# A change to a kernel

A Trainium2 kernel in raw Bass. Each change is traced through the code before it is run; then its result is given, and at the end why.

## The inputs

From the reference program:

~~~python
kernel_name = 'mk_rec_standalone_d1_rec_r8_e2b2ad'
_drawn_inputs = setup_inputs
def setup_inputs(seed: int=0):
    np.random.seed(seed)
    _w = jnp.asarray
    def _rec_inputs():
        import jax
        import jax.numpy as jnp
        _rk = jax.random.key(seed)
        r_query = -0.00154741 + 1.00114 * jax.random.normal(jax.random.fold_in(_rk, 1), (1024, 128), jnp.float32)
        r_keys = -0.00010897 + 0.999902 * jax.random.normal(jax.random.fold_in(_rk, 2), (1024, 200, 128), jnp.float32)
        r_mask = jax.random.randint(jax.random.fold_in(_rk, 3), (1024, 200), 0, 2, jnp.int32)
        return (r_query, r_keys, r_mask)
    r_query, r_keys, r_mask = _rec_inputs()
    def _L0_rec_setup():
        import jax, jax.numpy as jnp
        import numpy as np
        B, N, D = (256, 200, 128)
        H1, H2 = (256, 128)
        key = jax.random.key(seed)
        ks = jax.random.split(key, 6)
        query = jax.random.normal(ks[0], (B, D), dtype=jnp.float32)
        keys = jax.random.normal(ks[1], (B, N, D), dtype=jnp.float32)
        mask = jax.random.randint(ks[2], (B, N), 0, 2, dtype=jnp.int32)
        W1 = jax.random.normal(ks[3], (4 * D, H1), dtype=jnp.float32) / np.sqrt(4 * D)
        b1 = jnp.zeros((H1,), dtype=jnp.float32)
        W2 = jax.random.normal(ks[4], (H1, H2), dtype=jnp.float32) / np.sqrt(H1)
        b2 = jnp.zeros((H2,), dtype=jnp.float32)
        W3 = jax.random.normal(ks[5], (H2, 1), dtype=jnp.float32) / np.sqrt(H2)
        b3 = jnp.zeros((1,), dtype=jnp.float32)
        return {'query': query, 'keys': keys, 'mask': mask, 'W1': W1, 'b1': b1, 'W2': W2, 'b2': b2, 'W3': W3, 'b3': b3}
    _L0_rec_all = _L0_rec_setup()
    _L0_rec_in = {k: v for k, v in _L0_rec_all.items() if k in ('W1', 'b1', 'W2', 'b2', 'W3', 'b3')}
    del _L0_rec_all
    return {'r_query': r_query, 'r_keys': r_keys, 'r_mask': r_mask, 'L0_rec_W1': _L0_rec_in['W1'], 'L0_rec_b1': _L0_rec_in['b1'], 'L0_rec_W2': _L0_rec_in['W2'], 'L0_rec_b2': _L0_rec_in['b2'], 'L0_rec_W3': _L0_rec_in['W3'], 'L0_rec_b3': _L0_rec_in['b3']}
def setup_inputs(seed=0):
    import zlib
    import numpy as np
    out = dict(_drawn_inputs(seed))
    spreads = {'L0_rec_b1': (0.0, 0.1), 'L0_rec_b2': (0.0, 0.1)}
    factors = {}
    for name, (base, spread) in spreads.items():
        noise = np.random.default_rng([zlib.crc32(name.encode()), seed]).standard_normal(out[name].shape)
        drawn = base * np.exp(spread * noise) if base else spread * noise
        out[name] = jnp.asarray(drawn.astype(out[name].dtype))
    for name, factor in factors.items():
        out[name] = (out[name] * factor).astype(out[name].dtype)
    return out
~~~

## The kernel

This version passes the check below. Lines that stand in the diff are not repeated here, as marked.

~~~python
from contextlib import ExitStack
import concourse.bass as bass
from concourse import mybir
F32 = mybir.dt.float32
F32R = mybir.dt.float32r
I32 = mybir.dt.int32
ALU = mybir.AluOpType
ACT = mybir.ActivationFunctionType
AX_X = mybir.AxisListType.X
P = 128
MASKED_SCORE = -10000.0
LEAST_DENOMINATOR = 1e-12
PAIRS = 16
# ... lines 14 to 41 stand in the diff
    W = 2 * N_KEYS
    N_PAIRS = n_users // 2
    N_GROUPS = N_PAIRS // PAIRS
    GROUP_USERS = 2 * PAIRS
    N_ROUNDS = N_PAIRS // ROUND
# ... lines 47 to 53 stand in the diff
        def psum(name, shape):
            return ctx.enter_context(nc.psum_tensor(name, shape, F32))
        def sem(name):
# ... lines 57 to 92 stand in the diff
        kept_scores = sb("kept_scores", [P, W])
        masked_scores = sb("masked_scores", [P, 2, N_KEYS])
        exps = sb("exps", [P, 2, N_KEYS])
        kept_exps = sb("kept_exps", [P, 2, N_KEYS])
        top = sb("top", [P, 2])
        minus_top = sb("minus_top", [P, 2])
        exp_sum = sb("exp_sum", [P, 2])
# ... lines 100 to 124 stand in the diff
        hidden1_done = sem("hidden1_done")
        high1_done = sem("high1_done")
# ... lines 127 to 133 stand in the diff
        keep_done = sem("keep_done")
        fill_done = sem("fill_done")
        scores_read = sem("scores_read")
# ... lines 137 to 143 stand in the diff
            if not isinstance(value, int) or value > 0:
                eng.wait_ge(semaphore, value)
        def rounds(eng, body, lag_in_tail):
            body(0, ROUND, lambda t, lag: t >= lag)
            with eng.Fori(1, N_ROUNDS) as r:
                body(r, ROUND, lambda t, lag: True)
            if lag_in_tail:
                body(N_ROUNDS, lag_in_tail, lambda t, lag: t < lag)
        def starts_group(t, lag):
# ... lines 153 to 166 stand in the diff
                             keys_t[bass.ds(chunk, 1)].rearrange("o p n -> (o p) n")).then_inc(keys_loaded[c], 16)
# ... lines 168 to 191 stand in the diff
                    before = group - GROUPS_PER_ROUND
                    sp.wait_ge(hidden1_done, (before + 1) * PAIRS)
                    sp.wait_ge(weights_ready, (before + 1) * PAIRS)
                    load_users(group, g)
                    sp.wait_ge(keep_done, before + 1)
                    load_mask(group, g)
                    for n in range(CHUNKS_PER_GROUP):
                        c = g * CHUNKS_PER_GROUP + n
                        sp.wait_ge(pooled_done, before * PAIRS + (n + 1) * CHUNK)
                        load_keys(r * CHUNKS_PER_ROUND + c, c)
                    store(before, g)
            for g in range(GROUPS_PER_ROUND):
                group = N_GROUPS - GROUPS_PER_ROUND + g
                sp.wait_ge(pooled_done, (group + 1) * PAIRS)
                store(group, g)
            for g in range(GROUPS_PER_ROUND):
                sp.wait_ge(out_stored[g], 16 * N_ROUNDS)
# ... lines 209 to 223 stand in the diff
                    if active(t, LAG_SPLIT1):
                        low1(first + (t - LAG_SPLIT1), t)
            def low1(pair, t):
                b = (t - LAG_SPLIT1) % HIDDEN1_BUFS
                pool.wait_ge(high1_done, pair + 1)
                wait(pool, layer2_done, pair - HIDDEN1_BUFS + 1)
                nc.gpsimd.tensor_tensor(hidden1_low[:, b], hidden1[:, b], hidden1_high[:, b].bitcast(F32),
                                        ALU.subtract).then_inc(low1_done, 1)
# ... lines 232 to 252 stand in the diff
                    for s in range(2):
                        user = 2 * at + s
# ... lines 255 to 385 stand in the diff
                if at == 0:
                    wait(dve, out_stored[g], (r + (0 if t >= LAG_POOL else -1)) * 16)
                dve.wait_ge(spread_done, pair + 1)
                wait(dve, pooled_done, pair - 1)
                for s in range(2):
                    user = 2 * at + s
                    last = nc.vector.scalar_tensor_tensor(
                        out=product[:, at % 2, s], in0=keys[:, in_round, s * N_KEYS:(s + 1) * N_KEYS], scalar=1.0,
                        in1=spread_ps[:, s * N_KEYS:(s + 1) * N_KEYS], op0=ALU.mult, op1=ALU.mult,
                        accum_out=pooled[:, g, user:user + 1])
                last.then_inc(pooled_done, 1)
# ... lines 397 to 404 stand in the diff
                    if active(t, LAG_POOL):
                        pool_keys(first + (t - LAG_POOL), t, r)
                    if active(t, LAG_SPLIT1):
                        high1(first + (t - LAG_SPLIT1), t)
                    if active(t, 0):
# ... lines 410 to 427 stand in the diff
                if in_round % CHUNK == 0:
# ... lines 429 to 434 stand in the diff
                                                user_weights[:, b, s, h * P:(h + 1) * P],
                                                keys[:, in_round, s * N_KEYS:(s + 1) * N_KEYS],
# ... lines 437 to 470 stand in the diff
                    if active(t, LAG_LAYER1):
                        layer1(first + (t - LAG_LAYER1), t, r)
                    if active(t, LAG_LAYER2):
# ... lines 474 to 480 stand in the diff
    import numpy as np
    import concourse.bacc as bacc
    from concourse.bass_utils import run_bass_kernel_spmd
    keys = np.asarray(r_keys)
    n_users, n_keys, d = keys.shape
# ... lines 486 to 501 stand in the diff
    nc = bacc.Bacc("TRN2", target_bir_lowering=False, num_devices=1)
    args = [nc.dram_tensor(name, a.shape, mybir.dt.from_np(a.dtype), kind="ExternalInput").ap()
            for name, a in arrays.items()]
    out = nc.dram_tensor("out", (n_users // group_users, d, group_users), F32, kind="ExternalOutput").ap()
    target_attention_kernel(nc, *args, out)
    got = run_bass_kernel_spmd(nc, [arrays], core_ids=[0]).results[0]["out"]
    return np.ascontiguousarray(np.asarray(got).transpose(0, 2, 1)).reshape(n_users, d)
~~~

## The check

Each version is built for the chip and then run in the instruction-level simulator with its race detector on. The run must end, and the outputs must be finite and agree with the reference within bounds. A version can fail by a data race, a semaphore race, a deadlock, NaN or inf, wrong values, a read of memory that it has not written, or a refusal by the build. The simulator fills memory that was never written with NaN and refuses most reads of bytes that still belong to an earlier tile.

## Change 1, to the kernel above

~~~diff
--- before.py
+++ after.py
@@ -14,28 +14,28 @@
 GROUPS_PER_ROUND = 2
 ROUND = PAIRS * GROUPS_PER_ROUND
 CHUNK = 2
-LOW_ROW = 64
+TILE = 32
+TILES = P // TILE
+ROWS = PAIRS // TILES
 LAG_LAYER1 = 2
 LAG_HIDDEN1 = 2
 LAG_SPLIT1 = 3
 LAG_LAYER2 = 5
 LAG_HIDDEN2 = 5
-LAG_HIDDEN2_LOW = 6
-LAG_SCORE = 7
-LAG_TOP = PAIRS + LAG_SCORE
-LAG_EXP = LAG_TOP
-LAG_SUMS = LAG_TOP + 1
-LAG_HIGH_PROBS = LAG_TOP + 2
-LAG_LOW_PROBS = LAG_TOP + 3
-LAG_SPREAD = LAG_TOP + 4
+LAG_SCORE = 6
+LAG_SCORES_READ = PAIRS + LAG_SCORE
+LAG_TOP = LAG_SCORES_READ + 1
+LAG_SUMS = LAG_SCORES_READ + 2
+LAG_PROBS = LAG_SCORES_READ + 3
+LAG_SPREAD = LAG_SCORES_READ + 4
 LAG_POOL = LAG_SPREAD + 1
 WEIGHT_BUFS = 4
 HIDDEN1_BUFS = 4
-HIDDEN2_BUFS = 4
-def target_attention_kernel(nc, keys_t, query_t, mask, w1, b1, w2, b2, w3_column, w3_row, b3, out):
+HIDDEN2_BUFS = 8
+def target_attention_kernel(nc, keys_t, query_t, mask, w1, b1, w2, b2, w3, b3, out):
     n_chunks, _, chunk_columns = keys_t.shape
     n_users = query_t.shape[1]
-    N_KEYS = mask.shape[1] // 2
+    N_KEYS = mask.shape[-1] // 2
     H1 = w1.shape[1]
     H2 = w2.shape[1]
     HALVES = H1 // P
@@ -47,7 +47,9 @@
     CHUNKS_PER_ROUND = ROUND // CHUNK
     CHUNKS_PER_GROUP = PAIRS // CHUNK
     assert H2 == P and chunk_columns == CHUNK * W and n_chunks * CHUNK == N_PAIRS
-    assert N_ROUNDS * ROUND == N_PAIRS and PAIRS <= LOW_ROW
+    assert N_ROUNDS * ROUND == N_PAIRS
+    assert ROUND % HIDDEN1_BUFS == ROUND % HIDDEN2_BUFS == ROUND % WEIGHT_BUFS == PAIRS % TILES == 0
+    assert 2 * ROWS <= TILE
     with ExitStack() as ctx:
         def sb(name, shape, dt=F32):
             return ctx.enter_context(nc.sbuf_tensor(name, shape, dt))
@@ -57,36 +59,27 @@
             return ctx.enter_context(nc.semaphore(name))
         w1_sb = sb("w1_sb", [P, 4, H1])
         bias_weights = sb("bias_weights", [P, H1])
-        key_weights = sb("key_weights", [P, H1])
         w2_sb = sb("w2_sb", [P, HALVES, H2])
-        w2_scaled = sb("w2_scaled", [P, HALVES, H2])
         w2_high = sb("w2_high", [P, HALVES, H2], F32R)
         w2_low = sb("w2_low", [P, HALVES, H2], F32R)
-        w3_bc = sb("w3_bc", [P, H2])
-        w3_bc_negative = sb("w3_bc_negative", [P, H2])
-        w3_bc_size = sb("w3_bc_size", [P, H2])
-        w3_col = sb("w3_col", [P, 1])
-        w3_col_negative = sb("w3_col_negative", [P, 1])
-        w3_col_size = sb("w3_col_size", [P, 1])
-        w3_above = sb("w3_above", [P, 1])
-        w3_below = sb("w3_below", [P, 1])
         b1_sb = sb("b1_sb", [P, HALVES])
         b2_sb = sb("b2_sb", [P, 1])
-        b2_scaled = sb("b2_scaled", [P, 1])
         b3_sb = sb("b3_sb", [P, 1])
-        sign_window = sb("sign_window", [P, PAIRS + P], F32R)
-        selector_f = sb("selector_f", [P, PAIRS, P])
-        selector = sb("selector", [P, PAIRS, P], F32R)
-        per_user = sb("per_user", [P, N_GROUPS, 1 + HALVES, GROUP_USERS])
+        w3_window = sb("w3_window", [P, ROWS + TILE])
+        selector_f = sb("selector_f", [P, ROWS, TILES, P])
+        selector = sb("selector", [P, ROWS, TILES, P], F32R)
+        low_table = sb("low_table", [P, TILES, ROWS])
+        minus_low_row = sb("minus_low_row", [P, 1])
+        all_queries = sb("all_queries", [P, n_users])
+        all_biases = sb("all_biases", [P, N_GROUPS, HALVES, GROUP_USERS])
         keys = sb("keys", [P, ROUND, W])
-        user_cols = sb("user_cols", [P, GROUPS_PER_ROUND, 1 + HALVES, GROUP_USERS])
+        user_queries = sb("user_queries", [P, GROUPS_PER_ROUND, GROUP_USERS])
+        user_biases = sb("user_biases", [P, GROUPS_PER_ROUND, HALVES, GROUP_USERS])
         user_weights = sb("user_weights", [P, WEIGHT_BUFS, 2, H1])
         hidden1 = sb("hidden1", [P, HIDDEN1_BUFS, HALVES, W])
         hidden1_high = sb("hidden1_high", [P, HIDDEN1_BUFS, HALVES, W], F32R)
         hidden1_low = sb("hidden1_low", [P, HIDDEN1_BUFS, HALVES, W], F32R)
         hidden2 = sb("hidden2", [P, HIDDEN2_BUFS, W])
-        hidden2_high = sb("hidden2_high", [P, HIDDEN2_BUFS, W], F32R)
-        hidden2_low = sb("hidden2_low", [P, HIDDEN2_BUFS, W], F32R)
         mask_int = sb("mask_int", [P, GROUPS_PER_ROUND, W], I32)
         keep = sb("keep", [P, GROUPS_PER_ROUND, W])
         fill = sb("fill", [P, GROUPS_PER_ROUND, W])
@@ -100,25 +93,33 @@
         kept_sum = sb("kept_sum", [P, 2])
         denominator = sb("denominator", [P, 2])
         inverse = sb("inverse", [P, 2])
+        values = sb("values", [P, 2, N_KEYS])
+        values_high = sb("values_high", [P, W], F32R)
         probs = sb("probs", [P, GROUPS_PER_ROUND, W], F32R)
         product = sb("product", [P, 2, 2, N_KEYS])
         pooled = sb("pooled", [P, GROUPS_PER_ROUND, GROUP_USERS])
         layer1_ps = psum("layer1_ps", [P, 2, HALVES, 512])
-        layer2_ps = psum("layer2_ps", [P, 2, 512])
+        layer2_ps = psum("layer2_ps", [P, 512])
         score_ps = psum("score_ps", [P, 512])
         spread_ps = psum("spread_ps", [P, 512])
+        key_weights = psum("key_weights", [P, 512])
+        w1_loaded = sem("w1_loaded")
+        queries_all_loaded = sem("queries_all_loaded")
         consts_loaded = sem("consts_loaded")
+        w3_loaded = sem("w3_loaded")
         keys_loaded = [sem(f"keys_loaded{c}") for c in range(CHUNKS_PER_ROUND)]
-        users_loaded = [sem(f"users_loaded{g}") for g in range(GROUPS_PER_ROUND)]
+        queries_loaded = [sem(f"queries_loaded{g}") for g in range(GROUPS_PER_ROUND)]
+        biases_loaded = [sem(f"biases_loaded{g}") for g in range(GROUPS_PER_ROUND)]
         mask_loaded = [sem(f"mask_loaded{g}") for g in range(GROUPS_PER_ROUND)]
         out_stored = [sem(f"out_stored{g}") for g in range(GROUPS_PER_ROUND)]
-        setup_step = sem("setup_step")
+        window_cleared = sem("window_cleared")
         first_weights_ready = sem("first_weights_ready")
         bias_product_done = sem("bias_product_done")
         bias_done = sem("bias_done")
         masks_cleared = sem("masks_cleared")
         selector_step = sem("selector_step")
         selector_ready = sem("selector_ready")
+        w2_high_ready = sem("w2_high_ready")
         consts_ready = sem("consts_ready")
         weights_ready = sem("weights_ready")
         layer1_done = sem("layer1_done")
@@ -127,7 +128,6 @@
         low1_done = sem("low1_done")
         layer2_done = sem("layer2_done")
         hidden2_done = sem("hidden2_done")
-        low2_done = sem("low2_done")
         scores_done = sem("scores_done")
         spread_done = sem("spread_done")
         pooled_done = sem("pooled_done")
@@ -137,7 +137,9 @@
         masked_done = sem("masked_done")
         top_step = sem("top_step")
         exps_done = sem("exps_done")
-        probs_step = sem("probs_step")
+        sums_step = sem("sums_step")
+        values_done = sem("values_done")
+        high_probs_done = sem("high_probs_done")
         probs_done = sem("probs_done")
         block = ctx.enter_context(nc.Block())
         def wait(eng, semaphore, value):
@@ -153,14 +155,24 @@
             return (t - lag) % PAIRS == 0
         def slot(t, lag, n):
             return (t - lag) % n
+        def tile_and_row(at):
+            return at % TILES, at // TILES
+        def scored(r, t, lag, back=0):
+            return r * (ROUND // TILES) + (t - lag - back) // TILES + 1
+        BIAS_PARTS = 2
+        bias_banks = [[layer1_ps[:, 1, h, :] for h in range(HALVES)], [score_ps[:], spread_ps[:]]]
+        part_groups = N_GROUPS // BIAS_PARTS
         @block.sync
         def _(sp):
             def load_users(group, g):
-                sp.dma_start(user_cols[:, g], per_user[:, bass.ds(group, 1)].rearrange("p o a b -> p (o a) b")
-                             ).then_inc(users_loaded[g], 16)
+                sp.dma_start(user_queries[:, g], all_queries[:, bass.ds(group * GROUP_USERS, GROUP_USERS)]
+                             ).then_inc(queries_loaded[g], 16)
+                sp.dma_start(user_biases[:, g], all_biases[:, bass.ds(group, 1)].rearrange("p o a b -> p (o a) b")
+                             ).then_inc(biases_loaded[g], 16)
             def load_mask(group, g):
-                for row in (0, LOW_ROW):
-                    sp.dma_start(mask_int[row:row + PAIRS, g], mask[bass.ds(group * PAIRS, PAIRS), :]
+                for q in range(TILES):
+                    sp.dma_start(mask_int[TILE * q:TILE * q + 2 * ROWS, g],
+                                 mask[bass.ds(group, 1), q].rearrange("o p n -> (o p) n")
                                  ).then_inc(mask_loaded[g], 16)
             def load_keys(chunk, c):
                 sp.dma_start(keys[:, c * CHUNK:(c + 1) * CHUNK].rearrange("p a b -> p (a b)"),
@@ -168,24 +180,18 @@
             def store(group, g):
                 sp.dma_start(out[bass.ds(group, 1)].rearrange("o p n -> (o p) n"), pooled[:, g]
                              ).then_inc(out_stored[g], 16)
-            sp.dma_start(w1_sb[:], w1.rearrange("(a p) h -> p a h", p=P)).then_inc(consts_loaded, 16)
-            sp.dma_start(per_user[:, :, 0, :], query_t.rearrange("p (g u) -> p g u", u=GROUP_USERS)
-                         ).then_inc(consts_loaded, 16)
-            sp.dma_start(b1_sb[:], b1).then_inc(consts_loaded, 16)
-            sp.dma_start(w2_sb[:], w2.rearrange("(a p) h -> p a h", p=P)).then_inc(consts_loaded, 16)
-            sp.dma_start(w3_bc[:], w3_row.to_broadcast([P, H2])).then_inc(consts_loaded, 16)
-            sp.dma_start(w3_col[:], w3_column).then_inc(consts_loaded, 16)
-            sp.dma_start(b2_sb[:], b2).then_inc(consts_loaded, 16)
-            sp.dma_start(b3_sb[:], b3.to_broadcast([P, 1])).then_inc(consts_loaded, 16)
-            load_keys(0, 0)
-            sp.wait_ge(bias_done, 2 * HALVES)
+            sp.dma_start(w1_sb[:], w1.rearrange("(a p) h -> p a h", p=P)).then_inc(w1_loaded, 16)
+            sp.dma_start(all_queries[:], query_t).then_inc(queries_all_loaded, 16)
+            for c in range(CHUNKS_PER_GROUP):
+                load_keys(c, c)
             sp.wait_ge(masks_cleared, 1)
-            for g in range(GROUPS_PER_ROUND):
+            load_mask(0, 0)
+            for c in range(CHUNKS_PER_GROUP, CHUNKS_PER_ROUND):
+                load_keys(c, c)
+            load_mask(1, 1)
+            sp.wait_ge(bias_done, BIAS_PARTS * HALVES)
+            for g in range(1, GROUPS_PER_ROUND):
                 load_users(g, g)
-                load_mask(g, g)
-                for c in range(g * CHUNKS_PER_GROUP, (g + 1) * CHUNKS_PER_GROUP):
-                    if c:
-                        load_keys(c, c)
             with sp.Fori(1, N_ROUNDS) as r:
                 for g in range(GROUPS_PER_ROUND):
                     group = r * GROUPS_PER_ROUND + g
@@ -209,15 +215,17 @@
         @block.gpsimd
         def _(pool):
             nc.gpsimd.memset(mask_int[:], 0).then_inc(masks_cleared, 1)
-            nc.gpsimd.memset(selector_f[:], 0.0).then_inc(selector_step, 1)
+            nc.gpsimd.memset(selector_f[:], 0.0)
+            nc.gpsimd.memset(low_table[:], 0.0).then_inc(selector_step, 1)
             pool.wait_ge(selector_step, 1)
+            rows = [[-1, ROWS], [-TILE, TILES], [0, P]]
+            nc.gpsimd.affine_select(out=low_table[:], in_=low_table[:], compare_op=ALU.not_equal, fill=-1.0,
+                                    base=-ROWS, pattern=[[-TILE, TILES], [-1, ROWS]], channel_multiplier=1)
             nc.gpsimd.affine_select(out=selector_f[:], in_=selector_f[:], compare_op=ALU.not_equal, fill=1.0,
-                                    base=0, pattern=[[-1, PAIRS], [0, P]], channel_multiplier=1
-                                    ).then_inc(selector_step, 1)
+                                    base=0, pattern=rows, channel_multiplier=1).then_inc(selector_step, 1)
             pool.wait_ge(selector_step, 2)
             nc.gpsimd.affine_select(out=selector_f[:], in_=selector_f[:], compare_op=ALU.not_equal, fill=1.0,
-                                    base=-LOW_ROW, pattern=[[-1, PAIRS], [0, P]], channel_multiplier=1
-                                    ).then_inc(selector_ready, 1)
+                                    base=-ROWS, pattern=rows, channel_multiplier=1).then_inc(selector_ready, 1)
             def body(r, steps, active):
                 first = r * ROUND
                 for t in range(steps):
@@ -232,21 +240,30 @@
             rounds(pool, body, LAG_SPLIT1)
         @block.scalar
         def _(act):
-            act.wait_ge(consts_loaded, 16 * 8)
-            for n in range(2):
+            for to, src in ((b1_sb[:], b1), (w2_sb[:], w2.rearrange("(a p) h -> p a h", p=P)), (b2_sb[:], b2),
+                            (b3_sb[:], b3.to_broadcast([P, 1]))):
+                act.dma_start(to, src).then_inc(consts_loaded, 16)
+            act.wait_ge(window_cleared, 1)
+            for column in (ROWS, 2 * ROWS):
+                act.dma_start(w3_window[:, column:column + 1], w3).then_inc(w3_loaded, 16)
+            act.wait_ge(consts_loaded, 16 * 4)
+            for n in range(BIAS_PARTS):
                 for h in range(HALVES):
                     act.wait_ge(bias_product_done, n * HALVES + h + 1)
                     nc.scalar.activation(
-                        per_user[:, n * N_GROUPS // 2:(n + 1) * N_GROUPS // 2, 1 + h, :],
-                        layer1_ps[:, n, h, :].rearrange("p (g u) -> p g u", u=GROUP_USERS),
+                        all_biases[:, n * part_groups:(n + 1) * part_groups, h, :],
+                        bias_banks[n][h].rearrange("p (g u) -> p g u", u=GROUP_USERS),
                         ACT.Identity, bias=b1_sb[:, h:h + 1]).then_inc(bias_done, 1)
-            act.wait_ge(consts_ready, 1)
+            act.wait_ge(bias_done, BIAS_PARTS * HALVES)
             def hidden_layer1(pair, t, r):
                 b, ps = (t - LAG_HIDDEN1) % HIDDEN1_BUFS, slot(t, LAG_HIDDEN1, 2)
                 in_round = (t - LAG_HIDDEN1) % ROUND
                 g, at = in_round // PAIRS, in_round % PAIRS
-                if at == 0:
-                    wait(act, users_loaded[g], (r + (1 if t >= LAG_HIDDEN1 else 0)) * 16)
+                own_round = r if t >= LAG_HIDDEN1 else r - 1
+                in_first = isinstance(own_round, int) and own_round == 0 and g == 0
+                biases = all_biases[:, g] if in_first else user_biases[:, g]
+                if at == 0 and not in_first:
+                    act.wait_ge(biases_loaded[g], (own_round + min(g, 1)) * 16)
                 act.wait_ge(layer1_done, pair + 1)
                 wait(act, low1_done, pair - HIDDEN1_BUFS + 1)
                 for h in range(HALVES):
@@ -255,131 +272,117 @@
                         last = nc.scalar.activation(
                             hidden1[:, b, h, s * N_KEYS:(s + 1) * N_KEYS],
                             layer1_ps[:, ps, h, s * N_KEYS:(s + 1) * N_KEYS],
-                            ACT.Relu, bias=user_cols[:, g, 1 + h, user:user + 1])
+                            ACT.Relu, bias=biases[:, h, user:user + 1])
                 last.then_inc(hidden1_done, 1)
-            def hidden_layer2(pair, t):
-                b, ps = (t - LAG_HIDDEN2) % HIDDEN2_BUFS, slot(t, LAG_HIDDEN2, 2)
+            def hidden_layer2(pair, t, r):
+                b = slot(t, LAG_HIDDEN2, HIDDEN2_BUFS)
                 act.wait_ge(layer2_done, pair + 1)
-                wait(act, scores_done, pair - HIDDEN2_BUFS + 1)
-                nc.scalar.activation(hidden2[:, b], layer2_ps[:, ps, 0:W], ACT.Relu, bias=b2_scaled[:, 0:1])
-                nc.scalar.activation(hidden2_high[:, b], layer2_ps[:, ps, 0:W], ACT.Relu,
-                                     bias=b2_scaled[:, 0:1]).then_inc(hidden2_done, 1)
+                wait(act, scores_done, scored(r, t, LAG_HIDDEN2, HIDDEN2_BUFS))
+                nc.scalar.activation(hidden2[:, b], layer2_ps[:, 0:W], ACT.Relu, bias=b2_sb[:, 0:1]
+                                     ).then_inc(hidden2_done, 1)
             def exponentials(group):
                 act.wait_ge(top_step, group * 2 + 2)
-                wait(act, probs_done, group)
+                wait(act, sums_step, group * 3)
                 for s in range(2):
                     last = nc.scalar.activation(exps[:, s], masked_scores[:, s], ACT.Exp,
                                                 bias=minus_top[:, s:s + 1], accum_out=exp_sum[:, s:s + 1])
                 last.then_inc(exps_done, 1)
+            def make_values(group):
+                act.wait_ge(sums_step, group * 3 + 3)
+                wait(act, probs_done, group)
+                for s in range(2):
+                    last = nc.scalar.activation(values[:, s], kept_exps[:, s], ACT.Copy, scale=inverse[:, s:s + 1])
+                last.then_inc(values_done, 1)
             def body(r, steps, active):
                 first = r * ROUND
                 for t in range(steps):
                     if active(t, LAG_HIDDEN1):
                         hidden_layer1(first + (t - LAG_HIDDEN1), t, r)
                     if active(t, LAG_HIDDEN2):
-                        hidden_layer2(first + (t - LAG_HIDDEN2), t)
-                    if starts_group(t, LAG_EXP) and active(t, LAG_EXP):
-                        exponentials(r * GROUPS_PER_ROUND + (t - LAG_EXP) // PAIRS)
-            rounds(act, body, LAG_EXP + 1)
+                        hidden_layer2(first + (t - LAG_HIDDEN2), t, r)
+                    if starts_group(t, LAG_TOP) and active(t, LAG_TOP):
+                        exponentials(r * GROUPS_PER_ROUND + (t - LAG_TOP) // PAIRS)
+                    if starts_group(t, LAG_SUMS) and active(t, LAG_SUMS):
+                        make_values(r * GROUPS_PER_ROUND + (t - LAG_SUMS) // PAIRS)
+            rounds(act, body, LAG_SUMS + 1)
         @block.vector
         def _(dve):
-            steps_done = [0]
-            def then_wait(instruction):
-                steps_done[0] += 1
-                instruction.then_inc(setup_step, 1)
-                dve.wait_ge(setup_step, steps_done[0])
-            dve.wait_ge(consts_loaded, 16 * 8)
-            nc.vector.tensor_tensor(bias_weights[:], w1_sb[:, 0], w1_sb[:, 2], ALU.add
+            nc.vector.memset(w3_window[:], 0.0).then_inc(window_cleared, 1)
+            dve.wait_ge(w1_loaded, 16)
+            nc.vector.tensor_tensor(bias_weights[:], w1_sb[:, 0], w1_sb[:, 2], ALU.add)
+            nc.vector.tensor_tensor(key_weights[:, 0:H1], w1_sb[:, 1], w1_sb[:, 2], ALU.subtract
                                     ).then_inc(first_weights_ready, 1)
-            nc.vector.tensor_tensor(key_weights[:], w1_sb[:, 1], w1_sb[:, 2], ALU.subtract)
-            nc.vector.tensor_scalar(w3_bc_negative[:], w3_bc[:], -1.0, None, ALU.mult)
-            nc.vector.tensor_scalar(w3_above[:], w3_col[:], 0.0, None, ALU.is_gt)
-            nc.vector.tensor_scalar(w3_below[:], w3_col[:], 0.0, None, ALU.is_lt)
-            nc.vector.memset(sign_window[:].bitcast(mybir.dt.uint32), 0)
-            then_wait(nc.vector.tensor_scalar(w3_col_negative[:], w3_col[:], -1.0, None, ALU.mult))
-            nc.vector.tensor_tensor(w3_bc_size[:], w3_bc[:], w3_bc_negative[:], ALU.max)
-            nc.vector.tensor_tensor(sign_window[:, PAIRS:PAIRS + 1], w3_above[:], w3_below[:], ALU.subtract)
-            nc.vector.tensor_tensor(sign_window[:, PAIRS + LOW_ROW:PAIRS + LOW_ROW + 1], w3_above[:], w3_below[:],
-                                    ALU.subtract)
-            then_wait(nc.vector.tensor_tensor(w3_col_size[:], w3_col[:], w3_col_negative[:], ALU.max))
-            nc.vector.tensor_tensor(b2_scaled[:], b2_sb[:], w3_col_size[:], ALU.mult)
-            for h in range(HALVES):
-                last = nc.vector.tensor_tensor(w2_scaled[:, h], w2_sb[:, h], w3_bc_size[:], ALU.mult)
-            then_wait(last)
-            then_wait(nc.vector.tensor_copy(w2_high[:], w2_scaled[:]))
-            nc.vector.tensor_tensor(w2_low[:], w2_scaled[:], w2_high[:].bitcast(F32), ALU.subtract)
-            dve.wait_ge(selector_ready, 1)
-            nc.vector.tensor_copy(selector[:], selector_f[:]).then_inc(consts_ready, 1)
-            dve.wait_ge(consts_ready, 1)
+            dve.wait_ge(queries_all_loaded, 16)
+            dve.wait_ge(first_weights_ready, 1)
+            def finish_constants():
+                dve.wait_ge(consts_loaded, 16 * 4)
+                nc.vector.tensor_copy(w2_high[:], w2_sb[:]).then_inc(w2_high_ready, 1)
+                dve.wait_ge(w2_high_ready, 1)
+                nc.vector.tensor_tensor(w2_low[:], w2_sb[:], w2_high[:].bitcast(F32), ALU.subtract)
+                dve.wait_ge(selector_ready, 1)
+                nc.vector.tensor_reduce(minus_low_row[:], low_table[:].rearrange("p q i -> p (q i)"), AX_X, ALU.add)
+                nc.vector.tensor_copy(selector[:], selector_f[:]).then_inc(consts_ready, 1)
             def weights(pair, t, r):
                 b = t % WEIGHT_BUFS
                 g, at = t // PAIRS, t % PAIRS
-                if at == 0:
-                    wait(dve, users_loaded[g], r * 16 + 16)
+                in_first = isinstance(r, int) and g == 0
+                queries = all_queries[:, g * GROUP_USERS:(g + 1) * GROUP_USERS] if in_first else user_queries[:, g]
+                if at == 0 and not in_first:
+                    dve.wait_ge(queries_loaded[g], (r + min(g, 1)) * 16)
                 wait(dve, layer1_done, pair - WEIGHT_BUFS + 1)
                 for s in range(2):
                     user = 2 * at + s
                     last = nc.vector.scalar_tensor_tensor(
-                        out=user_weights[:, b, s], in0=w1_sb[:, 3], scalar=user_cols[:, g, 0, user:user + 1],
-                        in1=key_weights[:], op0=ALU.mult, op1=ALU.add)
+                        out=user_weights[:, b, s], in0=w1_sb[:, 3], scalar=queries[:, user:user + 1],
+                        in1=key_weights[:, 0:H1], op0=ALU.mult, op1=ALU.add)
                 last.then_inc(weights_ready, 1)
             def high1(pair, t):
                 b = (t - LAG_SPLIT1) % HIDDEN1_BUFS
                 dve.wait_ge(hidden1_done, pair + 1)
                 wait(dve, layer2_done, pair - HIDDEN1_BUFS + 1)
                 nc.vector.tensor_copy(hidden1_high[:, b], hidden1[:, b]).then_inc(high1_done, 1)
-            def low2(pair, t):
-                b = (t - LAG_HIDDEN2_LOW) % HIDDEN2_BUFS
-                dve.wait_ge(hidden2_done, pair + 1)
-                wait(dve, scores_done, pair - HIDDEN2_BUFS + 1)
-                nc.vector.tensor_tensor(hidden2_low[:, b], hidden2[:, b], hidden2_high[:, b].bitcast(F32),
-                                        ALU.subtract).then_inc(low2_done, 1)
             def convert_mask(r, g):
                 group = r * GROUPS_PER_ROUND + g
-                wait(dve, mask_loaded[g], r * 32 + 32)
+                wait(dve, mask_loaded[g], (r + 1) * 16 * TILES)
                 nc.vector.tensor_scalar(keep[:, g], mask_int[:, g], 0.0, None, ALU.is_gt).then_inc(keep_done, 1)
                 dve.wait_ge(keep_done, group + 1)
                 nc.vector.tensor_scalar(fill[:, g], keep[:, g], -1.0, -MASKED_SCORE, ALU.add, ALU.mult
                                         ).then_inc(fill_done, 1)
-            def softmax_top(group, g):
-                dve.wait_ge(scores_done, (group + 1) * PAIRS)
+            def read_scores(group, g):
+                dve.wait_ge(scores_done, (group + 1) * ROWS)
                 nc.vector.scalar_tensor_tensor(out=kept_scores[:], in0=score_ps[:, 0:W], scalar=b3_sb[:, 0:1],
                                                in1=keep[:, g], op0=ALU.add, op1=ALU.mult).then_inc(scores_read, 1)
                 dve.wait_ge(scores_read, group + 1)
                 dve.wait_ge(fill_done, group + 1)
                 nc.vector.tensor_tensor(masked_scores[:].rearrange("p s n -> p (s n)"), kept_scores[:], fill[:, g],
                                         ALU.add).then_inc(masked_done, 1)
+            def find_top(group, g):
                 dve.wait_ge(masked_done, group + 1)
                 nc.vector.tensor_reduce(top[:], masked_scores[:], AX_X, ALU.max).then_inc(top_step, 1)
                 dve.wait_ge(top_step, group * 2 + 1)
                 nc.vector.tensor_scalar(minus_top[:], top[:], -1.0, None, ALU.mult).then_inc(top_step, 1)
             def sums(group, g):
                 dve.wait_ge(exps_done, group + 1)
+                wait(dve, values_done, group)
                 for s in range(2):
                     last = nc.vector.scalar_tensor_tensor(
                         out=kept_exps[:, s], in0=exps[:, s], scalar=1.0, in1=keep[:, g, s * N_KEYS:(s + 1) * N_KEYS],
                         op0=ALU.mult, op1=ALU.mult, accum_out=kept_sum[:, s:s + 1])
-                last.then_inc(probs_step, 1)
-                dve.wait_ge(probs_step, group * 4 + 1)
+                last.then_inc(sums_step, 1)
+                dve.wait_ge(sums_step, group * 3 + 1)
                 nc.vector.scalar_tensor_tensor(out=denominator[:], in0=exp_sum[:], scalar=LEAST_DENOMINATOR,
-                                               in1=kept_sum[:], op0=ALU.mult, op1=ALU.max).then_inc(probs_step, 1)
-                dve.wait_ge(probs_step, group * 4 + 2)
-                nc.vector.reciprocal(inverse[:], denominator[:]).then_inc(probs_step, 1)
-            def high_probs(group, g):
-                dve.wait_ge(probs_step, group * 4 + 3)
+                                               in1=kept_sum[:], op0=ALU.mult, op1=ALU.max).then_inc(sums_step, 1)
+                dve.wait_ge(sums_step, group * 3 + 2)
+                nc.vector.reciprocal(inverse[:], denominator[:]).then_inc(sums_step, 1)
+            def make_probs(group, g):
+                dve.wait_ge(values_done, group + 1)
+                values_row = values[:].rearrange("p s n -> p (s n)")
+                nc.vector.tensor_copy(values_high[:], values_row).then_inc(high_probs_done, 1)
+                dve.wait_ge(high_probs_done, group + 1)
                 wait(dve, spread_done, (group - GROUPS_PER_ROUND + 1) * PAIRS)
-                for s in range(2):
-                    last = nc.vector.tensor_scalar(probs[:, g, s * N_KEYS:(s + 1) * N_KEYS], kept_exps[:, s],
-                                                   inverse[:, s:s + 1], None, ALU.mult)
-                last.then_inc(probs_step, 1)
-            def low_probs(group, g):
-                dve.wait_ge(probs_step, group * 4 + 4)
-                for s in range(2):
-                    low = probs[LOW_ROW:P, g, s * N_KEYS:(s + 1) * N_KEYS]
-                    last = nc.vector.scalar_tensor_tensor(
-                        out=low, in0=kept_exps[LOW_ROW:P, s], scalar=inverse[LOW_ROW:P, s:s + 1],
-                        in1=low.bitcast(F32), op0=ALU.mult, op1=ALU.subtract)
-                last.then_inc(probs_done, 1)
+                nc.vector.scalar_tensor_tensor(out=probs[:, g], in0=values_high[:].bitcast(F32),
+                                               scalar=minus_low_row[:, 0:1], in1=values_row,
+                                               op0=ALU.mult, op1=ALU.add).then_inc(probs_done, 1)
             def pool_keys(pair, t, r):
                 in_round = (t - LAG_POOL) % ROUND
                 g, at = in_round // PAIRS, in_round % PAIRS
@@ -397,8 +400,8 @@
             def body(r, steps, active):
                 first = r * ROUND
                 for t in range(steps):
-                    for part, lag in ((softmax_top, LAG_TOP), (sums, LAG_SUMS), (high_probs, LAG_HIGH_PROBS),
-                                      (low_probs, LAG_LOW_PROBS)):
+                    for part, lag in ((read_scores, LAG_SCORES_READ), (find_top, LAG_TOP), (sums, LAG_SUMS),
+                                      (make_probs, LAG_PROBS)):
                         if starts_group(t, lag) and active(t, lag):
                             groups = (t - lag) // PAIRS
                             part(r * GROUPS_PER_ROUND + groups, groups % GROUPS_PER_ROUND)
@@ -410,18 +413,19 @@
                         weights(first + t, t, r)
                         if t % PAIRS == PAIRS // 2:
                             convert_mask(r, t // PAIRS)
-                    if active(t, LAG_HIDDEN2_LOW):
-                        low2(first + (t - LAG_HIDDEN2_LOW), t)
+                        if t == 1 and isinstance(r, int):
+                            finish_constants()
             rounds(dve, body, LAG_POOL)
         @block.tensor
         def _(pe):
             pe.wait_ge(first_weights_ready, 1)
-            for n in range(2):
+            pe.wait_ge(queries_all_loaded, 16)
+            part_users = n_users // BIAS_PARTS
+            for n in range(BIAS_PARTS):
                 for h in range(HALVES):
-                    nc.tensor.matmul(layer1_ps[:, n, h, :], bias_weights[:, h * P:(h + 1) * P],
-                                     per_user[:, n * N_GROUPS // 2:(n + 1) * N_GROUPS // 2, 0, :],
+                    nc.tensor.matmul(bias_banks[n][h], bias_weights[:, h * P:(h + 1) * P],
+                                     all_queries[:, n * part_users:(n + 1) * part_users],
                                      start=True, stop=True).then_inc(bias_product_done, 1)
-            pe.wait_ge(bias_done, 2 * HALVES)
             def layer1(pair, t, r):
                 b, ps = (t - LAG_LAYER1) % WEIGHT_BUFS, slot(t, LAG_LAYER1, 2)
                 in_round = (t - LAG_LAYER1) % ROUND
@@ -429,6 +433,8 @@
                     wait(pe, keys_loaded[in_round // CHUNK], (r + (1 if t >= LAG_LAYER1 else 0)) * 16)
                 pe.wait_ge(weights_ready, pair + 1)
                 wait(pe, hidden1_done, pair - 1)
+                if isinstance(pair, int) and pair == 1:
+                    pe.wait_ge(bias_done, BIAS_PARTS * HALVES)
                 for h in range(HALVES):
                     for s in range(2):
                         last = nc.tensor.matmul(layer1_ps[:, ps, h, s * N_KEYS:(s + 1) * N_KEYS],
@@ -437,34 +443,39 @@
                                                 start=True, stop=True)
                 last.then_inc(layer1_done, 1)
             def layer2(pair, t):
-                b, ps = (t - LAG_LAYER2) % HIDDEN1_BUFS, slot(t, LAG_LAYER2, 2)
+                b = slot(t, LAG_LAYER2, HIDDEN1_BUFS)
                 parts = [(w, x, h) for h in range(HALVES) for w, x in
                          ((w2_high, hidden1_high), (w2_low, hidden1_high), (w2_high, hidden1_low))]
                 pe.wait_ge(low1_done, pair + 1)
-                wait(pe, hidden2_done, pair - 1)
+                if isinstance(pair, int) and pair == 0:
+                    pe.wait_ge(consts_ready, 1)
+                wait(pe, hidden2_done, pair)
                 for n, (w, x, h) in enumerate(parts):
-                    last = nc.tensor.matmul(layer2_ps[:, ps, 0:W], w[:, h], x[:, b, h],
+                    last = nc.tensor.matmul(layer2_ps[:, 0:W], w[:, h], x[:, b, h],
                                             start=(n == 0), stop=(n == len(parts) - 1))
                 last.then_inc(layer2_done, 1)
             def score(pair, t, r):
-                b = (t - LAG_SCORE) % HIDDEN2_BUFS
-                at = (t - LAG_SCORE) % PAIRS
-                if at == 0:
+                row = (t - LAG_SCORE) % PAIRS // TILES
+                if row == 0:
                     wait(pe, scores_read, r * GROUPS_PER_ROUND + (t - LAG_SCORE) // PAIRS)
-                pe.wait_ge(low2_done, pair + 1)
-                signs = sign_window[:, PAIRS - at:PAIRS - at + P]
-                nc.tensor.matmul(score_ps[:, 0:W], signs, hidden2_high[:, b], start=(at == 0), stop=False)
-                nc.tensor.matmul(score_ps[:, 0:W], signs, hidden2_low[:, b], start=False,
-                                 stop=(at == PAIRS - 1)).then_inc(scores_done, 1)
+                pe.wait_ge(hidden2_done, pair + 1)
+                if isinstance(pair, int) and pair == TILES - 1:
+                    pe.wait_ge(w3_loaded, 16 * 2)
+                for q in range(TILES):
+                    b = slot(t, LAG_SCORE + TILES - 1 - q, HIDDEN2_BUFS)
+                    last = nc.tensor.matmul(score_ps[TILE * q:TILE * (q + 1), 0:W],
+                                            w3_window[:, ROWS - row:ROWS - row + TILE], hidden2[:, b],
+                                            start=(row == 0), stop=(row == ROWS - 1))
+                last.then_inc(scores_done, 1)
             def spread(pair, t, r):
                 in_round = (t - LAG_SPREAD) % ROUND
                 g, at = in_round // PAIRS, in_round % PAIRS
+                q, row = tile_and_row(at)
                 if at == 0:
                     pe.wait_ge(probs_done, r * GROUPS_PER_ROUND + (t - LAG_SPREAD) // PAIRS + 1)
                 wait(pe, pooled_done, pair)
-                nc.tensor.matmul(spread_ps[:, 0:W], selector[:, at], probs[:, g], start=True, stop=True
+                nc.tensor.matmul(spread_ps[:, 0:W], selector[:, row, q], probs[:, g], start=True, stop=True
                                  ).then_inc(spread_done, 1)
-            pe.wait_ge(consts_ready, 1)
             def body(r, steps, active):
                 first = r * ROUND
                 for t in range(steps):
@@ -474,7 +485,7 @@
                         layer2(first + (t - LAG_LAYER2), t)
                     if active(t, LAG_SPREAD):
                         spread(first + (t - LAG_SPREAD), t, r)
-                    if active(t, LAG_SCORE):
+                    if (t - LAG_SCORE) % TILES == TILES - 1 and active(t, LAG_SCORE):
                         score(first + (t - LAG_SCORE), t, r)
             rounds(pe, body, LAG_SPREAD)
 def kernel(r_query, r_keys, r_mask, L0_rec_W1, L0_rec_b1, L0_rec_W2, L0_rec_b2, L0_rec_W3, L0_rec_b3):
@@ -486,16 +497,17 @@
     chunk_users = 2 * CHUNK
     group_users = 2 * PAIRS
     keys_t = keys.reshape(n_users // chunk_users, chunk_users, n_keys, d).transpose(0, 3, 1, 2)
+    masks = np.asarray(r_mask).reshape(n_users // group_users, ROWS, TILES, 2 * n_keys).transpose(0, 2, 1, 3)
+    masks = np.concatenate([masks, masks], axis=2)
     arrays = {
         "keys_t": keys_t.reshape(n_users // chunk_users, d, chunk_users * n_keys),
         "query_t": np.asarray(r_query).T,
-        "mask": np.asarray(r_mask).reshape(n_users // 2, 2 * n_keys),
+        "mask": masks,
         "w1": np.asarray(L0_rec_W1),
         "b1": np.asarray(L0_rec_b1).reshape(-1, P).T,
         "w2": np.asarray(L0_rec_W2),
         "b2": np.asarray(L0_rec_b2).reshape(P, 1),
-        "w3_column": np.asarray(L0_rec_W3).reshape(P, 1),
-        "w3_row": np.asarray(L0_rec_W3).reshape(1, P),
+        "w3": np.asarray(L0_rec_W3).reshape(P, 1),
         "b3": np.asarray(L0_rec_b3).reshape(1, 1),
     }
     arrays = {name: np.ascontiguousarray(a) for name, a in arrays.items()}
~~~

### Trace

1. Inventory in diff order.
- Constants: `TILE = 32`, `TILES = 4`, `ROWS = 4`, new lags, `HIDDEN2_BUFS = 8`, one `w3` input.
- Asserts on buffer counts.
- SBUF: sign, scaled-w2 and hidden2 high/low buffers go. `w3_window`, `low_table`, `minus_low_row`, `all_queries`, `all_biases`, `values` and `values_high` come.
- PSUM: `layer2_ps` shrinks to one bank; `key_weights` takes one.
- Semaphores are split or added; `low2_done` and `probs_step` go.
- Helpers `scored`, `tile_and_row`, `bias_banks`.
- SP: split user loads, four mask DMAs per group, new start order.
- Pool: `low_table` and a tiled selector.
- ACT: constant DMAs, bias evacuation, single `hidden2` write, `make_values`.
- DVE: short setup, `finish_constants`, split softmax parts, `make_probs`.
- PE: bias banks, single-bank layer 2, column-tiled score.
- Host: masks reordered and doubled.

2. Space. PSUM: `layer1_ps` 2*2*512*4 = 8 KiB (4 banks), plus `layer2_ps`, `score_ps`, `spread_ps`, `key_weights`: 8 banks, exactly full. SBUF: `hidden2` grows to 12,800 B where the three old buffers took 19,200 B; the selectors keep 8,192 B each; `all_queries` plus `all_biases` is 12,288 B, as `per_user` was. The largest item, `keys`, is 51,200 B. Growth is small.

3. Do the bias products collide with the pipeline? With 1024 users, each part is 512 columns, one bank. The targets are `layer1_ps[:, 1, h]`, `score_ps` and `spread_ps`. Layer 1 for pair 0 uses slot 0, so it may start at once. Pair 1 uses slot 1, and `if isinstance(pair, int) and pair == 1` waits for `bias_done` 4. Score and spread follow that wait on PE. ACT reads a bank only after the matching `bias_product_done`. The operand `bias_weights` is covered by the later increment on the in-order VectorE queue.

4. Is `key_weights` in PSUM legal? VectorE writes 4-byte data, and `weights` reads one PSUM tensor, with `w1_sb[:, 3]` in SBUF. The Trainium skill's PSUM page allows one PSUM tensor input and fp32 writes. The read after the write is held by `dve.wait_ge(first_weights_ready, 1)`. No other engine touches that bank.

5. First-group operands. Group 0 reads `all_queries`, guarded by `queries_all_loaded` 16. Group 1 waits `(0 + 1) * 16`, met by the single start load. In round 1, group 0 waits 16, its first load; group 1 waits 32, its second. Biases: at t = 0, 1 of round r, `in_round` is 30, 31, so g = 1 and no wait is needed; at t = 2 the wait is r*16, at t = 18 it is (r+1)*16. In the tail `own_round` is 15, so `in_first` is false. SP issues `load_users` after `bias_done` 4, which also orders it behind the query load through PE and ACT. Reloads wait for `hidden1_done` and `weights_ready`.

6. Masks. The host array is [32, 4, 8, 400]; pair `at` = row*4 + q lands at partitions 32q+row and 32q+row+4. Each DMA writes 8 partitions, and four give 64 increments against `(r + 1) * 16 * TILES`. The other rows hold the memset zero, ordered by `masks_cleared`. Reload waits for `keep_done`. The values agree with the score layout only if the latter uses the same rows; step 7 checks that.

7. Score. `w3_window` has 36 columns, with w3 in columns 4 and 8. The slice starts at 4 - row, so w3 falls on output rows row and row+4. This matches step 6. For row 3 the slice is 1:33, within 36. At t = 9, pair 3: `b = slot(t, 9 - q, 8)` gives buffers 0, 1, 2, 3 for q = 0..3. At t = 21, pair 15: row 3, buffers 4..7. In the loop at t = 1, pair is first - 5, 27 in round 1, row 2, buffers 0..3, which hold pairs 24..27.

8. Does one tile's `start` destroy another tile's sum? Each q has its own `start=(row == 0)` and writes a full 32-partition quadrant. The skill's PSUM page says the cleared region is bank times written quadrants, and that groups in different quadrants are independent. Rows 8..31 receive zeros, so no score partition is unwritten. Output starts 0, 32, 64, 96 are the legal column tiles. All four use the same full row range, so the row-tile collision does not arise.

9. `w3_window` bytes: the memset increments `window_cleared`; ACT waits for it before two DMAs; PE waits `w3_loaded` 32 at pair 3, before its first read. Does PE also see `hidden2`? `hidden2_done >= pair + 1` covers all four.

10. `hidden2` reuse: pair 8 at t = 13 waits `(13 - 13)//4 + 1 = 1`, the score of pairs 0..3. Pairs 0..7 give values of 0 or less and skip the wait. Round 1, t = 5 (pair 32) waits 8 + (-8)//4 + 1 = 7, covering pairs 24..27. Correct. `layer2_ps`: pair p waits `hidden2_done >= p`, so ACT has finished p - 1.

11. Score read: `scores_done` counts 4 per group; at t = 22 DVE waits `(group + 1) * ROWS`. PE starts the next group at t = 25 after `scores_read` 1. No bank overlap.

12. Pool setup. The affine value p - row - 32q, with bases 0 and -4, selects both rows of each pair; `low_table` puts -1 at p = 32q + 4 + i. Steps 1 and 2 of `selector_step` separate the passes, and each core uses its own partitions. `low_table` precedes `selector_ready` in queue order. The reduction gives -1 on low rows, 0 elsewhere.

13. Is `minus_low_row` read on VectorE without a completion wait? The skill warns that the pipeline drain does not protect such a read. Here the reduction precedes `consts_ready`; PE layer 2 of pair 0 waits for it, and `hidden2_done`, `scores_done` and later `values_done` lead back to DVE. That chain closes it. `b3_sb` is covered by the `consts_loaded` 64 wait; `w2_high` by `w2_high_ready`.

14. Softmax buffers. `exps` is rewritten after `sums_step >= group * 3`; `kept_exps`, `inverse` after `values_done >= group`; `values` after `probs_done >= group`; `probs` after `spread_done >= (group - 1) * 16`. `masked_scores` is rewritten at t = 38, after DVE saw `exps_done`. The sum counter takes three increments per group and the waits use +1, +2, +3. Empty rows give exps 1, kept sum 0, denominator 2e-10, inverse finite, value 0: no NaN. High rows hold rounded v, low rows v minus its rounding, and the selector adds both.

15. Deadlock. In group 0: scores end on PE at t = 21, DVE 22 and 23, ACT 23, DVE 24, ACT 24, DVE 25, PE 26, pooling 27. Each wait points to an earlier step or to an earlier place in the same step. PE step t waits for pooling of t - 27 on DVE step t, whose preceding parts need only ACT step t - 1. Layer 2 needs ACT's prior step. ACT constants and the DVE memset form no cycle. SP's key loads stay ahead: pair 33 pools-free chunk at t = 28, used at t = 34. Tail ranges 24 + 1, 26, 27 cover the last parts.

16. `ACT.Copy` with a pointer scale and no bias: the ACT page says scale may be a per-partition pointer. How the builder takes it for Copy is not printed; the existing functions need no new operand type otherwise.

17. Weighing. No fault was found. The riskiest new access is the four-quadrant accumulation in `score_ps`, closed by `start=(row == 0)` per quadrant and the `scores_read` wait. Residual doubt lies in builder rules for the column tiles and Copy. The forecast is a pass.

Verdict before the run: it passes the check (chance of passing: 82 in 100).

### Result

The version passed the check.

## Why change 1 passed

A near version read memory that it had not written, or went out of bounds:

~~~text
RuntimeError: Attempt to read data for sbuf tensor user_biases (id: 23) accessed memory that's uninitialized
~~~

From that version to this one:

~~~diff
--- before.py
+++ after.py
@@ -191,4 +191,6 @@
             load_mask(1, 1)
             sp.wait_ge(bias_done, BIAS_PARTS * HALVES)
+            for g in range(1, GROUPS_PER_ROUND):
+                load_users(g, g)
             with sp.Fori(1, N_ROUNDS) as r:
                 for g in range(GROUPS_PER_ROUND):
@@ -259,8 +261,8 @@
                 g, at = in_round // PAIRS, in_round % PAIRS
                 own_round = r if t >= LAG_HIDDEN1 else r - 1
-                in_first = isinstance(own_round, int) and own_round == 0
+                in_first = isinstance(own_round, int) and own_round == 0 and g == 0
                 biases = all_biases[:, g] if in_first else user_biases[:, g]
                 if at == 0 and not in_first:
-                    act.wait_ge(biases_loaded[g], own_round * 16)
+                    act.wait_ge(biases_loaded[g], (own_round + min(g, 1)) * 16)
                 act.wait_ge(layer1_done, pair + 1)
                 wait(act, low1_done, pair - HIDDEN1_BUFS + 1)
@@ -324,8 +326,8 @@
                 b = t % WEIGHT_BUFS
                 g, at = t // PAIRS, t % PAIRS
-                in_first = isinstance(r, int)
+                in_first = isinstance(r, int) and g == 0
                 queries = all_queries[:, g * GROUP_USERS:(g + 1) * GROUP_USERS] if in_first else user_queries[:, g]
                 if at == 0 and not in_first:
-                    dve.wait_ge(queries_loaded[g], r * 16)
+                    dve.wait_ge(queries_loaded[g], (r + min(g, 1)) * 16)
                 wait(dve, layer1_done, pair - WEIGHT_BUFS + 1)
                 for s in range(2):
~~~

The place that could most easily break is group 1's biases across the loop boundary. Hidden layer 1 lags two steps, so pairs 30 and 31 of round 0 are handled at t = 0 and 1 of the first `Fori` trip. There `own_round = r - 1` is a loop expression, not an int, so `in_first` is false and ACT reads `user_biases[:, 1]`. `at` is 14 and 15, so no wait runs.

In the near version, round 0 read `all_biases[:, g]` for both groups and no load preceded the loop. SP's first load into `user_biases[:, 1]`, made for group 3, waits for `hidden1_done` 32, which needs those two pairs finished. The slice was therefore unwritten, which fits the message on `user_biases`; it names no instruction, so pair 30 as the reader is likely.

Here `for g in range(1, GROUPS_PER_ROUND):` loads group 1 after `bias_done` 4. The added `and g == 0` makes group 1 use that copy from pair 16, where `(own_round + min(g, 1)) * 16` waits for 16; pairs 30 and 31 follow on the same queue. Later rounds wait `(r + 1) * 16`, counting the extra load.

The rule comes from the code and the message: a slice read through a loop-carried lag must be written before that read in the loop's first trip.

The trace in hindsight. Step 5 decided it: pairs 30 and 31 fall in group 1, the start load gives 16, and later loads give 32 in round 1. It did not say that `own_round` stops being an int inside `Fori`.

Step 2's "Growth is small" is false: the SBUF buffers shrink by about 7 KB per partition, since the three hidden2 buffers alone give back 6,400 B and `values` with `values_high` add 3,200 B. The conclusion that the tensors fit is unharmed.

Step 15 has two false phrases. "need only ACT step t - 1": `read_scores` also waits for PE's scores of step t - 1 (21 for 22), and `make_probs` for `spread_done`. "pair 33 pools-free chunk at t = 28": pair 1 is pooled at t = 28, since 28 - 27 = 1, which frees chunk 0 for pair 32 at t = 34. Neither creates a cycle.

Step 16 left open whether Copy takes a pointer scale. The pass settles that the build accepts it, and likewise the column tiles; a chip is not run.

To carry over. When a first-round shortcut is chosen by `isinstance(..., int)` and a stage lags the loop, trace the leftover pairs in the first `Fori` trip and find who wrote the buffer they switch to.
